# A change to a kernel

A Trainium2 kernel in raw Bass. Each change is traced through the code before it is run; then its result is given, and at the end why.

## The inputs

The reference program's inputs, by name, type and shape:

~~~text
x: float32 [12500, 16]
src: int32 [412500]
dst: int32 [412500]
edge_attr_8: float32 [412500, 8]
edge_weight1: float32 [412500, 1]
L0_gnn_edge_w: float32 [3, 8, 256]
L0_gnn_edge_b: float32 [3, 256]
L0_gnn_root_w: float32 [3, 16, 16]
L0_gnn_root_b: float32 [3, 16]
L0_gnn_bn_gamma: float32 [2, 16]
L0_gnn_bn_beta: float32 [2, 16]
L0_gnn_pred_w: float32 [16, 16]
L0_gnn_pred_b: float32 [16]
L1_gnn_W: float32 [16, 16]
L1_gnn_b: float32 [16]
~~~

## The kernel

This version passes the check below. Parts that the changes do not touch are left out, as marked.

~~~python
import numpy as np
# ... lines 2 to 8 stand in the diff
P = 128
N, D, EF, E, LAYERS = 12500, 16, 8, 412500, 3
FB = EF + 1
ROW = FB * D
NB = -(-N // P)
NPAD = NB * P
LAST = N - (NB - 1) * P
T = 26
CHUNKS = 124
STREAM = T * CHUNKS
EPAD = P * STREAM
SLOTS = 2
GB = 7
# ... lines 22 to 31 stand in the diff
def build(nc, io):
    ctx = ExitStack()
    def sb(name, shape, dt=F32):
        return ctx.enter_context(nc.sbuf_tensor(name, shape, dt))
    def sem(name):
        return Count(ctx.enter_context(nc.semaphore(name)))
    def slots(make, name, *a):
        return [make(f"{name}{s}", *a) for s in range(SLOTS)]
    with ctx:
# ... lines 41 to 46 stand in the diff
        dst = sb("dst", [P, STREAM], I32)
        same = sb("same", [P, STREAM])
        x = sb("x_res", [P, NB, D])
        h = sb("h", [P, NB, D])
        agg = sb("agg", [P, NB, D])
        root = sb("root", [P, NB, D])
        tmp = sb("tmp", [P, NB, D])
        ident = sb("ident", [P, P])
# ... lines 55 to 60 stand in the diff
        gamma = sb("gamma", [P, LAYERS - 1, D])
        beta = sb("beta", [P, LAYERS - 1, D])
        ends_i = sb("ends_i", [P, NB], I32)
        has = sb("has", [P, NB])
        cnt = sb("cnt", [P, NB])
        cum = sb("cum", [P, NB])
        tot = sb("tot", [P, NB])
# ... lines 68 to 73 stand in the diff
        head_lo = sb("head_lo", [P, P])
        head_hi = sb("head_hi", [P, NB])
        head_lo_i = sb("head_lo_i", [P, 2], I32)
        row_i = sb("row_i", [D, 3, P], I32)
# ... lines 78 to 81 left out
        carry = sb("carry", [P, D + 1])
        carry_hi = sb("carry_hi", [P, NB, D])
        idx = slots(sb, "idx", [P, T], I32)
        G = slots(sb, "gathered", [P, T, ROW])
# ... lines 86 to 101 stand in the diff
        s_free = slots(sem, "s_free")
        s_idx = slots(sem, "s_idx")
        s_run = slots(sem, "s_run")
        s_runfree = slots(sem, "s_runfree")
        s_step = sem("s_step")
        s_hot = slots(sem, "s_hot")
        s_hotfree = slots(sem, "s_hotfree")
        s_hs = slots(sem, "s_hs")
        s_tr = slots(sem, "s_tr")
        s_hT = slots(sem, "s_hT")
# ... lines 112 to 117 stand in the diff
        s_tab = sem("s_tab")
        s_out = sem("s_out")
        tick = {e: sem(f"s_tick_{e}") for e in ("pool", "act", "dve", "pe", "sp")}
        programs = {e: [] for e in ("sync", "gpsimd", "scalar", "vector", "tensor")}
        def on(engine):
            return programs[engine].append
        def gate(eng, who, s, value):
            eng.wait_ge(s.sem, value)
            eng.sem_inc(tick[who].sem, 1)
        def bump(s, n=1):
            s.n += n
            return s.n
# ... lines 130 to 136 stand in the diff
                e.dma_start(tile[tuple(slice(None) for _ in shape)], ap).then_inc(s_in.sem, 16)
        on("sync")(sync_start)
        bump(s_in, 16 * len(loads))
        IN_ALL = s_in.n
        def step(e, ins):
            ins.then_inc(s_step.sem, 1)
            s_step.n += 1
            e.wait_ge(s_step.sem, s_step.n)
        def tt(e, out, a, b, op):
            return e.tensor_tensor(out, a, b, op)
        INIT_ALL = 3 + 2 * SLOTS
        def vector_start(e):
            e.memset(ones[:, :], 1.0).then_inc(s_init.sem, 1)
            e.memset(zeros[:, :], 0.0).then_inc(s_init.sem, 1)
            for s in range(SLOTS):
                e.memset(hs[s][:, :], 1.0).then_inc(s_init.sem, 1)
                e.memset(run[s][:, :, :], 0.0).then_inc(s_init.sem, 1)
                e.memset(G[s][:, 0, 0:1], 0.0).then_inc(s_free[s].sem, 1)
            e.memset(carry[:, D:D + 1], 1.0).then_inc(s_init.sem, 1)
            e.wait_ge(s_in.sem, IN_ALL)
            e.wait_ge(s_init.sem, INIT_ALL)
# ... lines 158 to 170 left out
            step(e, e.tensor_scalar(head_hi[:, :], lanes[:, 0:NB], edge_m[:, 1:2], None, ALU.is_equal))
            rf, rpl, rpf = (row_i[:, k, :] for k in range(3))
            tt(e, row_m[:, 0, :], rf, rpl, ALU.is_equal)
            step(e, tt(e, row_m[:, 1, :], rpf, rpl, ALU.is_equal))
# ... lines 175 to 181 stand in the diff
                    e.sem_inc(c.sem, 1)
            on(engine)(f)
            for c in counts:
                c.n = 1
# ... lines 186 to 192 stand in the diff
        def spread(t):
            return t.unsqueeze(2).to_broadcast([P, NB, D])
        def norm_relu():
# ... lines 196 to 199 left out
            def vec(e):
                step(e, e.tensor_reduce(stat[:, :], x[:, :, :], AX.X, ALU.add))
                step(e, e.tensor_scalar(stat[:, :], stat[:, :], 1.0 / D, None, ALU.mult))
                step(e, tt(e, h[:, :, :], x[:, :, :], spread(stat[:, :]), ALU.subtract))
                step(e, tt(e, tmp[:, :, :], h[:, :, :], h[:, :, :], ALU.mult))
                step(e, e.tensor_reduce(stat2[:, :], tmp[:, :, :], AX.X, ALU.add))
                e.tensor_scalar(stat2[:, :], stat2[:, :], 1.0 / D, LN_EPS, ALU.mult,
                                ALU.add).then_inc(s_v.sem, 1)
                e.wait_ge(s_a.sem, a0 + 1)
                step(e, e.reciprocal(stat2[:, :], stat[:, :]))
                step(e, tt(e, tmp[:, :, :], h[:, :, :], spread(stat2[:, :]), ALU.mult))
                step(e, e.tensor_scalar(h[:, :, :], tmp[:, :, :], 0.0, None, ALU.max))
            on("vector")(vec)
            def act(e):
                e.wait_ge(s_v.sem, v0)
                e.activation(stat[:, :], stat2[:, :], ACT.Sqrt).then_inc(s_a.sem, 1)
            on("scalar")(act)
# ... lines 217 to 223 stand in the diff
                 dict(hs=s_hs, tr=s_tr, hT=s_hT, mm=s_mm, rows=s_rows, rf=s_rowsfree).items()}
            per_bank = 512 // width if width * GB > 512 else GB
            pieces = [(k, min(per_bank, GB - k)) for k in range(0, GB, per_bank)]
            store_sems = slots(sem, f"s_store{len(programs['sync'])}_") if store else None
            def act(e):
                e.wait_ge(s_v.sem, v_ready)
                with e.Fori(0, GROUPS // SLOTS) as i:
                    for s in range(SLOTS):
                        gate(e, "act", s_tr[s], i + b["tr"][s])
                        hf = h[:, :, :].rearrange("p b d -> p (b d)")
                        e.copy(hs[s][:, 0:GB * D],
                               hf[:, bass.ds((i * SLOTS + s) * GB * D, GB * D)]).then_inc(s_hs[s].sem, 1)
                    for s in range(SLOTS):
                        gate(e, "act", s_tr[s], i + b["tr"][s] + 1)
                        gate(e, "act", s_mm[s], i + b["mm"][s])
                        e.copy(hT[s][:, :], pT[s][0:GB * D + 1, 0:P]).then_inc(s_hT[s].sem, 1)
            on("scalar")(act)
            def pe(e):
                if wait_weights is not None:
                    e.wait_ge(wait_weights[0].sem, wait_weights[1])
                with e.Fori(0, GROUPS // SLOTS) as i:
                    for s in range(SLOTS):
                        gate(e, "pe", s_hs[s], i + b["hs"][s] + 1)
                        e.transpose(pT[s][0:GB * D + 1, 0:P], hs[s][:, :], ident[:, :]).then_inc(s_tr[s].sem, 1)
                    for s in range(SLOTS):
                        gate(e, "pe", s_hT[s], i + b["hT"][s] + 1)
                        gate(e, "pe", s_rows[s], i + b["rows"][s])
                        for n, (k, m) in enumerate(pieces):
                            ins = e.matmul(pY[s][:, n, 0:m * width], hT[s][:, :],
                                           weights[:, k * width:(k + m) * width], start=True, stop=True)
                        ins.then_inc(s_mm[s].sem, 1)
            on("tensor")(pe)
            def vec(e):
                with e.Fori(0, GROUPS // SLOTS) as i:
                    for s in range(SLOTS):
                        gate(e, "dve", s_mm[s], i + b["mm"][s] + 1)
                        if store:
                            gate(e, "dve", s_rowsfree[s], i + b["rf"][s])
                        for n, (k, m) in enumerate(pieces):
                            ps = pY[s][:, n, 0:m * width].rearrange("p (b c) -> p b c", c=width)
                            ins = out_fn(e, s, ps, i * SLOTS + s, k, m)
                        ins.then_inc(s_rows[s].sem, 1)
            on("vector")(vec)
            it = GROUPS // SLOTS
            if store:
                def sp(e):
                    with e.Fori(0, it) as i:
# ... lines 271 to 274 left out
                        for s in range(SLOTS):
                            gate(e, "sp", store_sems[s], i * 16 + 16)
                            e.sem_inc(s_rowsfree[s].sem, 1)
                    e.sem_inc(s_tab.sem, 1)
                on("sync")(sp)
                bump(s_tab)
# ... lines 281 to 287 stand in the diff
                for c, v in ready.get("act", ()):
                    e.wait_ge(c.sem, v)
# ... lines 290 to 297 stand in the diff
                    e.wait_ge(c.sem, v)
                with e.Fori(0, iters) as i:
                    for s in range(SLOTS):
                        gate(e, "pool", s_idx[s], i + b_idx[s] + 1)
                        for t in range(steps):
                            e.indirect_dma_start(
                                out=G[s][:, t, 0:width], out_offset=None, in_=table[:, :],
# ... lines 305 to 409 stand in the diff
            return v
        def node_ends():
            p0, v0 = s_p.n, s_v.n
            hf = [c.n for c in s_hotfree]
            bump(s_p)
            bump(s_v, 2)
            def vec1(e):
                for s in range(SLOTS):
                    e.wait_ge(s_hotfree[s].sem, hf[s])
                e.tensor_copy(cnt[:, :], pC[:, 0:NB]).then_inc(s_v.sem, 1)
                e.wait_ge(s_p.sem, p0 + 1)
# ... lines 421 to 426 left out
                e.tensor_copy(ends_i[:, :], cum[:, :]).then_inc(s_v.sem, 1)
            on("vector")(vec1)
            def pe(e):
                e.wait_ge(s_v.sem, v0 + 1)
                e.matmul(pC[:, NB:2 * NB], ones[:, :], cnt[:, :], start=True, stop=True)
                e.matmul(pC[:, 2 * NB:3 * NB], upper[:, :], cnt[:, :], start=True, stop=True
                         ).then_inc(s_p.sem, 1)
            on("tensor")(pe)
            return v0 + 2
        def nodes(name, is_max, ends_ready):
# ... lines 437 to 442 left out
            def vec_carry(e):
                e.wait_ge(s_run[(CHUNKS - 1) % SLOTS].sem, run_v)
                e.tensor_copy(state[:, :], run_last[:, T - 1, :]).then_inc(s_v.sem, 1)
                e.wait_ge(s_p.sem, p0 + 1)
# ... lines 447 to 456 left out
                e.memset(sink[:, :], 0.0).then_inc(s_v.sem, 1)
                e.wait_ge(s_p.sem, p0 + 2)
                step(e, e.tensor_copy(carry[:, 0:D], pT[1][:, 0:D]))
                e.tensor_tensor(carry_hi[:, :, :], head_hi[:, :].unsqueeze(2).to_broadcast([P, NB, D]),
                                carry[:, 0:D].unsqueeze(1).to_broadcast([P, NB, D]),
                                ALU.mult).then_inc(s_v.sem, 1)
            on("vector")(vec_carry)
            rows_b = [c.n for c in s_rows]
            def pe(e):
                e.wait_ge(s_v.sem, v0 + 1)
                e.transpose(pT[0][0:D, 0:P], state[:, :], ident[:, :]).then_inc(s_p.sem, 1)
                e.wait_ge(s_v.sem, v0 + 2)
                e.transpose(pT[1][:, 0:D], carry_row[:, :], ident[0:D, 0:D]).then_inc(s_p.sem, 1)
                e.wait_ge(s_v.sem, v0 + 3)
                for s in range(SLOTS):
                    e.wait_ge(s_rows[s].sem, rows_b[s])
                flat = carry_hi[:, :, :].rearrange("p b d -> p (b d)")
                w = NB * D // 4
                for k in range(4):
                    e.matmul(pY[k // 2][:, k % 2, 0:w], head_lo[:, :], flat[:, k * w:(k + 1) * w],
                             start=True, stop=True)
# ... lines 478 to 491 stand in the diff
                tflat = tmp[:, :, :].rearrange("p b d -> p (b d)")
                w = NB * D // 4
                if is_max:
                    step(e, e.tensor_scalar(stat[:, :], pY[0][:, 2, 0:NB], BIG, -BIG, ALU.mult, ALU.add))
                    for k in range(4):
                        ins = e.tensor_copy(tflat[:, k * w:(k + 1) * w], pY[k // 2][:, k % 2, 0:w])
# ... lines 498 to 500 left out
                else:
                    for k in range(4):
                        ins = tt(e, tflat[:, k * w:(k + 1) * w], flat[:, k * w:(k + 1) * w],
# ... lines 504 to 507 left out
        def batch_norm(layer):
# ... lines 509 to 517 left out
            def vec(e):
                step(e, tt(e, agg[:, :, :], agg[:, :, :], root[:, :, :], ALU.add))
                pads_to_zero(e, agg)
                e.tensor_reduce(bn[:, 0, :], agg[:, :, :].rearrange(per_feature), AX.X, ALU.add
                                ).then_inc(s_v.sem, 1)
                e.wait_ge(s_p.sem, p0 + 1)
# ... lines 524 to 527 left out
                e.tensor_reduce(bn[:, 0, :], tmp[:, :, :].rearrange(per_feature), AX.X, ALU.add
                                ).then_inc(s_v.sem, 1)
                e.wait_ge(s_p.sem, p0 + 2)
                e.tensor_scalar(bn[:, 1, :], pT[0][:, 0:D], 1.0 / N, BN_EPS, ALU.mult, ALU.add
                                ).then_inc(s_v.sem, 1)
# ... lines 533 to 539 left out
            def pe(e):
                for k in range(2):
                    e.wait_ge(s_v.sem, v0 + 1 + k)
                    e.matmul(pT[0][:, 0:D], ones[:, :], bn[:, 0, :], start=True, stop=True
                             ).then_inc(s_p.sem, 1)
            on("tensor")(pe)
            def act(e):
                e.wait_ge(s_v.sem, v0 + 3)
                e.activation(bn[:, 2, :], bn[:, 1, :], ACT.Sqrt).then_inc(s_a.sem, 1)
            on("scalar")(act)
            publish_h()
        norm_relu()
# ... lines 552 to 562 stand in the diff
            def conv_out(e, s, ps, g, k, m):
                e.tensor_copy(rows[s][:, k:k + m, :], ps[:, :, 0:ROW])
# ... lines 565 to 574 stand in the diff
            if layer < LAYERS - 1:
                batch_norm(layer)
            else:
# ... lines 578 to 587 left out
        all_rows = [c.n for c in s_rows]
        def order_x(e):
            for s in range(SLOTS):
                e.wait_ge(s_rows[s].sem, all_rows[s])
# ... lines 592 to 597 stand in the diff
            e.dma_start(max_table.rearrange("(b p) c -> p b c", p=P), h[:, :, :]).then_inc(max_stored.sem, 16)
        on("sync")(store_h)
# ... lines 600 to 606 stand in the diff
        on("vector")(take_agg)
        publish_h()
        node_product(lin_w[:, 1, :], D, residual_out, False)
        done = [c.n for c in s_rows]
        def write_out(e):
            for s in range(SLOTS):
                e.wait_ge(s_rows[s].sem, done[s])
            e.dma_start(io["out"], x[:, :, :]).then_inc(s_out.sem, 16)
# ... lines 615 to 627 left out
def kernel(**inputs):
    import concourse.bacc as _bacc
    from concourse.bass_utils import run_bass_kernel_spmd as _run
    def streams(a, fill):
        a = np.asarray(a).reshape(E, -1)
        out = np.full((EPAD, a.shape[1]), fill, a.dtype)
        out[:E] = a
        return out.reshape(P, -1)
# ... lines 636 to 642 left out
    dst = streams(f["dst"], NPAD - 1)
# ... lines 644 to 649 left out
    conv_w = []
    for layer in range(LAYERS):
# ... lines 652 to 658 left out
    order = np.arange(P)
    arrays = {
        "src": streams(f["src"], 0), "dst": dst, "attr": streams(f["edge_attr_8"], 0),
        "weight": streams(f["edge_weight1"], 0),
# ... lines 663 to 668 stand in the diff
        "gamma": np.broadcast_to(f["L0_gnn_bn_gamma"], (P, LAYERS - 1, D)),
        "beta": np.broadcast_to(f["L0_gnn_bn_beta"], (P, LAYERS - 1, D)),
        "borders": np.stack([first, last, prev_last, next_first], axis=1),
# ... lines 672 to 675 left out
    io = {k[3:]: nc.dram_tensor(k, v.shape, mybir.dt.from_np(v.dtype), kind="ExternalInput").ap()
          for k, v in arrays.items()}
    io["out"] = nc.dram_tensor("out", (P, NB, D), F32, kind="ExternalOutput").ap()
    build(nc, io)
    got = _run(nc, [arrays], core_ids=[0]).results[0]["out"]
    return np.asarray(got).transpose(1, 0, 2).reshape(NPAD, D)[:N]
~~~

## The check

Each version is built for the chip and then run in the instruction-level simulator with its race detector on. The run must end, and the outputs must be finite and agree with the reference within bounds. A version can fail by a data race, a semaphore race, a deadlock, NaN or inf, wrong values, a read of memory that it has not written, or a refusal by the build. The simulator fills memory that was never written with NaN and refuses most reads of bytes that still belong to an earlier tile. The race detector takes semaphore waits and drains, with what follows from them, as order. Queue order serves between TensorE's matmuls and transposes, except in the row-tile case below; on another engine it does not order a compute instruction's write after an earlier compute instruction's read, whatever the distance. It also counts as data races, when nothing orders them, two engines on one PSUM bank and 32-partition quadrant, reads included; two matmuls from different row tiles of one tiling mode into one bank and quadrant; and two Pool instructions in which different Q7 cores both read or both write the same 16 partitions, the cores being counted from each operand's start partition. A wait on an engine's compute instruction covers its earlier compute instructions. Most reads of SBUF or PSUM bytes last written under another tensor's name are refused, padding included.

## Change 1, to the kernel above

~~~diff
--- before.py
+++ after.py
@@ -2,7 +2,7 @@
 import concourse.bass as bass
 from concourse import mybir
 from contextlib import ExitStack
-F32, BF16, I32 = mybir.dt.float32, mybir.dt.bfloat16, mybir.dt.int32
+F32, BF16, F16, I32 = mybir.dt.float32, mybir.dt.bfloat16, mybir.dt.float16, mybir.dt.int32
 ALU = mybir.AluOpType
 ACT = mybir.ActivationFunctionType
 AX = mybir.AxisListType
@@ -22,10 +22,16 @@
 GROUPS = NB // GB
 CW = ROW + D
 PER_BANK = 512 // CW
+TP = 7
+TG = T - TP
+QUARTERS = 4
+FARS = -(-NB // QUARTERS)
+PE_EDGES = TP * P
+FAR = 2.0 ** 126
 BIG = 1.5e38
 LN_EPS = BN_EPS = 1e-5
 assert EPAD >= E and E > (P - 1) * STREAM and GROUPS * GB == NB and GROUPS % SLOTS == 0
-assert CHUNKS % SLOTS == 0
+assert CHUNKS % SLOTS == 0 and CHUNKS <= P and TP == GB and FARS * D <= 512
 class Count:
     def __init__(self, sem):
         self.sem, self.n = sem, 0
@@ -41,6 +47,8 @@
         conv_table = nc.dram_tensor("conv_table", (NPAD, ROW), F32, kind="Internal").ap()
         max_table = nc.dram_tensor("max_table", (NPAD, D), F32, kind="Internal").ap()
         scanned = nc.dram_tensor("scanned", (EPAD, D), F32, kind="Internal").ap()
+        key_rows = nc.dram_tensor("key_rows", (CHUNKS, PE_EDGES), F16, kind="Internal").ap()
+        far_rows = nc.dram_tensor("far_rows", (CHUNKS, PE_EDGES), F16, kind="Internal").ap()
         conv_rows = conv_table.rearrange("(b p) c -> p b c", p=P)
         scanned_rows = scanned.rearrange("(p t) c -> p (t c)", p=P)
         src = sb("src", [P, STREAM], I32)
@@ -55,6 +63,7 @@
         upper = sb("upper", [P, P])
         ones = sb("ones", [P, P])
         lanes = sb("lanes", [P, P])
+        lanes_b = sb("lanes_b", [P, P], BF16)
         real = sb("real", [P, 1])
         conv_w = sb("conv_w", [GB * D + 1, GB * CW])
         lin_w = sb("lin_w", [GB * D + 1, 2, GB * D])
@@ -68,6 +77,7 @@
         stat = sb("stat", [P, NB])
         stat2 = sb("stat2", [P, NB])
         bn = sb("bn", [P, 4, D])
+        sink = sb("sink", [P, 1])
         zeros = sb("zeros", [P, P], BF16)
         edge_i = sb("edge_i", [P, 4], I32)
         edge_m = sb("edge_m", [P, 6])
@@ -86,16 +96,29 @@
         attr = slots(sb, "attr", [P, T, EF])
         msg = sb("msg", [P, T, D])
         run = slots(sb, "run", [P, T, D])
-        dst_lo = slots(sb, "dst_lo", [P, T], I32)
-        dst_hi = slots(sb, "dst_hi", [P, T], I32)
+        dst_i = slots(sb, "dst_i", [P, 2, T], I32)
+        dst_b = slots(sb, "dst_b", [P, 2, T], BF16)
         hot_lo = slots(sb, "hot_lo", [P, T, P], BF16)
         hot_hi = slots(sb, "hot_hi", [P, T, NB], BF16)
+        parts = [sb(f"part{k}", [P, FARS * QUARTERS, D], BF16) for k in range(3)]
+        quarter_lane = sb("quarter_lane", [P, QUARTERS])
+        far_mask = sb("far_mask", [FARS, FARS, D], BF16)
+        keys = slots(sb, "keys", [P, PE_EDGES], F16)
+        fars = slots(sb, "fars", [FARS, PE_EDGES], F16)
+        hot_key = slots(sb, "hot_key", [P, QUARTERS, PE_EDGES], BF16)
+        not_far = slots(sb, "not_far", [FARS, PE_EDGES], BF16)
+        xe = slots(sb, "xe", [P, TP * D])
+        xeT = sb("xeT", [TP * D, P])
+        pe_src = sb("pe_src", [CHUNKS, PE_EDGES], I32)
+        pe_tmp = sb("pe_tmp", [CHUNKS, PE_EDGES], I32)
         hs = slots(sb, "hs", [P, GB * D + 1])
         hT = slots(sb, "hT", [GB * D + 1, P])
         rows = slots(sb, "rows", [P, GB, ROW])
         pT = [ctx.enter_context(nc.psum_tensor(f"pT{s}", [P, 512], F32)) for s in range(SLOTS)]
         pY = [ctx.enter_context(nc.psum_tensor(f"pY{s}", [P, 3, 512], F32)) for s in range(SLOTS)]
         pC = pT[1]
+        pE = pY[0]
+        pG = [pY[1][:, k, 0:FARS * D] for k in range(2)]
         s_in = sem("s_in")
         s_w = sem("s_w")
         s_init = sem("s_init")
@@ -112,6 +135,14 @@
         s_mm = slots(sem, "s_mm")
         s_rows = slots(sem, "s_rows")
         s_rowsfree = slots(sem, "s_rowsfree")
+        s_keys = sem("s_keys")
+        s_hotk = slots(sem, "s_hotk")
+        s_gath = sem("s_gath")
+        s_pick = sem("s_pick")
+        s_xt = sem("s_xt")
+        s_xeT = sem("s_xeT")
+        s_prod = sem("s_prod")
+        s_rowsG = slots(sem, "s_rowsG")
         s_v = sem("s_v")
         s_p = sem("s_p")
         s_a = sem("s_a")
@@ -130,7 +161,8 @@
         loads = [(src, io["src"]), (dst, io["dst"]), (x, io["x"]), (ident, io["ident"]),
                  (upper, io["upper"]), (lanes, io["lanes"]), (real, io["real"]),
                  (lin_w, io["lin_w"]), (gamma, io["gamma"]), (beta, io["beta"]),
-                 (edge_i, io["borders"]), (row_i, io["borders_row"]), (conv_w, io["conv_w"][0])]
+                 (edge_i, io["borders"]), (pe_src, io["pe_src"]),
+                 (quarter_lane, io["quarter_lane"]), (far_mask, io["far_mask"]), (row_i, io["borders_row"]), (conv_w, io["conv_w"][0])]
         def sync_start(e):
             for tile, ap in loads:
                 shape = list(tile.shape)
@@ -175,7 +207,22 @@
             step(e, tt(e, row_m[:, 2, :], row_m[:, 0, :], row_m[:, 1, :], ALU.mult))
             e.tensor_scalar(row_m[:, 3, :], row_m[:, 0, :], BIG, -BIG, ALU.mult, ALU.add)
             step(e, e.tensor_scalar(row_m[:, 4, :], row_m[:, 2, :], BIG, -BIG, ALU.mult, ALU.add))
+            e.tensor_copy(lanes_b[:, :], lanes[:, :])
+            for part in parts:
+                e.memset(part[:, NB:FARS * QUARTERS, :], 0.0)
+            step(e, e.tensor_scalar(pe_tmp[:, :], pe_src[:, :], QUARTERS * P - 1, None, ALU.bitwise_and))
+            step(e, e.tensor_copy(keys[0][0:CHUNKS, :], pe_tmp[:, :]))
+            step(e, e.tensor_scalar(pe_tmp[:, :], pe_src[:, :], 9, None, ALU.logical_shift_right))
+            e.tensor_copy(keys[1][0:CHUNKS, :], pe_tmp[:, :]).then_inc(s_v.sem, 1)
         on("vector")(vector_start)
+        bump(s_v)
+        def sync_keys(e):
+            e.wait_ge(s_v.sem, 1)
+            for ap, half in ((key_rows, keys[0]), (far_rows, keys[1])):
+                e.dma_start(ap, half[0:CHUNKS, :]).then_inc(s_keys.sem, 16)
+            e.wait_ge(s_keys.sem, 32)
+        on("sync")(sync_keys)
+        assert QUARTERS * P == 1 << 9
         def credits(name, engine, counts):
             def f(e):
                 for c in counts:
@@ -186,7 +233,10 @@
         for c in s_free:
             c.n = 1
         credits("sp", "sync", s_runfree + s_rowsfree)
-        credits("pe", "tensor", s_tr + s_mm + s_hotfree)
+        credits("pe", "tensor", s_tr + s_mm + s_hotfree + [s_prod])
+        credits("act", "scalar", s_rowsG)
+        credits("dve", "vector", [s_pick, s_pick])
+        s_pick.n = 2
         credits("dve", "vector", s_rows)
         for c in s_rows:
             c.n = 1
@@ -217,7 +267,7 @@
             publish_h()
         def publish_h():
             bump(s_v)
-            on("vector")(lambda e: e.tensor_copy(tmp[:, 0, 0:1], h[:, 0, 0:1]).then_inc(s_v.sem, 1))
+            on("vector")(lambda e: e.memset(sink[:, :], 0.0).then_inc(s_v.sem, 1))
         def node_product(weights, width, out_fn, store, wait_weights=None):
             v_ready = s_v.n
             b = {k: [c.n for c in cs] for k, cs in
@@ -281,7 +331,7 @@
             for cs in (s_hs, s_tr, s_hT, s_mm, s_rows) + ((s_rowsfree,) if store else ()):
                 for c in cs:
                     bump(c, it)
-        def gather(name, indices, ready, table, width, steps, iters, vec_chunk, extra_ready=None):
+        def gather(name, indices, ready, table, width, steps, stride, iters, vec_chunk=None, act_after=None):
             got = slots(sem, f"s_got_{name}")
             b_free, b_idx = [c.n for c in s_free], [c.n for c in s_idx]
             def act(e):
@@ -290,8 +340,10 @@
                 with e.Fori(0, iters) as i:
                     for s in range(SLOTS):
                         gate(e, "act", s_free[s], i + b_free[s])
-                        e.copy(idx[s][:, 0:steps], indices[:, bass.ds((i * SLOTS + s) * steps, steps)]
+                        e.copy(idx[s][:, 0:steps], indices[:, bass.ds((i * SLOTS + s) * stride, steps)]
                                ).then_inc(s_idx[s].sem, 1)
+                        if act_after is not None:
+                            act_after(e, i, s)
             on("scalar")(act)
             def pool(e):
                 for c, v in ready.get("pool", ()):
@@ -305,105 +357,274 @@
                                 in_offset=bass.IndirectOffsetOnAxis(ap=idx[s][:, t:t + 1], axis=0)
                             ).then_inc(got[s].sem, 16)
             on("gpsimd")(pool)
-            def vec(e):
-                base = s_step.n
-                per = [0]
-                def chain(ins):
-                    ins.then_inc(s_step.sem, 1)
-                    per[0] += 1
-                    return per[0]
-                with e.Fori(0, iters) as i:
-                    PER = vec_chunk.steps * SLOTS
-                    def order(ins):
-                        k = chain(ins)
-                        gate(e, "dve", s_step, base + i * PER + k)
-                    for s in range(SLOTS):
-                        gate(e, "dve", got[s], (i + 1) * (16 * steps))
-                        vec_chunk(e, i, s, order)
-                    assert per[0] == PER, (per[0], PER)
-                s_step.n += PER * iters
-            on("vector")(vec)
+            if vec_chunk is not None:
+                def vec(e):
+                    with e.Fori(0, iters) as i:
+                        for s in range(SLOTS):
+                            gate(e, "dve", got[s], (i + 1) * (16 * steps))
+                            vec_chunk(e, i, s)
+                on("vector")(vec)
             for c in s_free + s_idx:
                 bump(c, iters)
-        def edges(name, table, width, attr_dram, attr_width, ready, is_max, count):
+            return got
+        def edges(name, table, width, attr_dram, attr_width, ready, is_max, count, v_parts):
             iters = CHUNKS // SLOTS
-            b_free, b_run, b_rf = ([c.n for c in cs] for cs in (s_free, s_run, s_runfree))
-            b_hot, b_hf = ([c.n for c in cs] for cs in (s_hot, s_hotfree))
+            b_free, b_run, b_rf, b_hot, b_hf, b_hotk, b_rg = (
+                [c.n for c in cs] for cs in (s_free, s_run, s_runfree, s_hot, s_hotfree, s_hotk, s_rowsG))
+            b_gath, b_pick, b_xt, b_xeT, b_prod = (c.n for c in (s_gath, s_pick, s_xt, s_xeT, s_prod))
             loaded = slots(sem, f"s_attr_{name}")
+            keyed = slots(sem, f"s_keyed_{name}")
             stored = slots(sem, f"s_stored_{name}")
+            HEAD = 3
+            def load_keys(e, n, s):
+                e.dma_start(keys[s][:, :], key_rows[bass.ds(n, 1), :].to_broadcast([P, PE_EDGES])
+                            ).then_inc(keyed[s].sem, 16)
+                e.dma_start(fars[s][:, :], far_rows[bass.ds(n, 1), :].to_broadcast([FARS, PE_EDGES])
+                            ).then_inc(keyed[s].sem, 16)
+            def sp_pair(e, i, more_keys):
+                for s in range(SLOTS):
+                    gate(e, "sp", s_free[s], i + b_free[s])
+                    e.dma_start(attr[s][:, :, 0:attr_width].rearrange("p t f -> p (t f)")
+                                if attr_width == EF else attr1[s],
+                                attr_dram[:, bass.ds((i * SLOTS + s) * T * attr_width, T * attr_width)]
+                                ).then_inc(loaded[s].sem, 16)
+                    if more_keys:
+                        gate(e, "sp", s_hotk[s], i + b_hotk[s] + 1)
+                        load_keys(e, i * SLOTS + s + SLOTS, s)
+                for s in range(SLOTS):
+                    gate(e, "sp", s_run[s], i + b_run[s] + 1)
+                    e.dma_start(scanned_rows[:, bass.ds((i * SLOTS + s) * T * D, T * D)],
+                                run[s][:, :, :].rearrange("p t d -> p (t d)")).then_inc(stored[s].sem, 16)
+                for s in range(SLOTS):
+                    gate(e, "sp", stored[s], i * 16 + 16)
+                    e.sem_inc(s_runfree[s].sem, 1)
             def sp(e):
-                with e.Fori(0, iters) as i:
-                    for s in range(SLOTS):
-                        gate(e, "sp", s_free[s], i + b_free[s])
-                        e.dma_start(attr[s][:, :, 0:attr_width].rearrange("p t f -> p (t f)")
-                                    if attr_width == EF else attr1[s],
-                                    attr_dram[:, bass.ds((i * SLOTS + s) * T * attr_width, T * attr_width)]
-                                    ).then_inc(loaded[s].sem, 16)
-                    for s in range(SLOTS):
-                        gate(e, "sp", s_run[s], i + b_run[s] + 1)
-                        e.dma_start(scanned_rows[:, bass.ds((i * SLOTS + s) * T * D, T * D)],
-                                    run[s][:, :, :].rearrange("p t d -> p (t d)")).then_inc(stored[s].sem, 16)
-                    for s in range(SLOTS):
-                        gate(e, "sp", stored[s], i * 16 + 16)
-                        e.sem_inc(s_runfree[s].sem, 1)
+                for s in range(SLOTS):
+                    if b_hotk[s]:
+                        e.wait_ge(s_hotk[s].sem, b_hotk[s])
+                    load_keys(e, s, s)
+                with e.Fori(0, iters - 1) as i:
+                    sp_pair(e, i, True)
+                sp_pair(e, iters - 1, False)
                 e.sem_inc(s_tab.sem, 1)
             on("sync")(sp)
             bump(s_tab)
-            def chunk(e, i, s, order):
-                c = i * SLOTS + s
+            def after(i, s):
+                return (i, 1) if s == 0 else (i + 1, 0)
+            def pe_step(e, i, s, j):
+                g = s * TP + j
+                bank = g % 2
+                gate(e, "pe", s_pick, i * (SLOTS * TP) + (b_pick + g - 1))
+                for q in range(QUARTERS):
+                    for k, part in enumerate(parts):
+                        view = part[:, :, :].rearrange("p (r q) d -> p q r d", q=QUARTERS)[:, q]
+                        e.matmul(pG[bank], hot_key[s][:, q, j * P:(j + 1) * P], view,
+                                 start=(q == 0 and k == 0), stop=False)
+                e.matmul(pG[bank], not_far[s][:, j * P:(j + 1) * P], far_mask[:, :, :],
+                         start=False, stop=True).then_inc(s_gath.sem, 1)
+            def pe_body(e, i, s, more, counted):
+                o = 1 - s
+                ni, ns = after(i, s)
+                n = i * SLOTS + s
+                for j in range(HEAD, TP):
+                    pe_step(e, i, s, j)
+                if more:
+                    gate(e, "pe", s_hotk[ns], ni + (b_hotk[ns] + 1))
+                    pe_step(e, ni, ns, 0)
+                if not is_max:
+                    gate(e, "pe", s_pick, n * TP + (TP + b_pick))
+                    e.transpose(pT[0][0:TP * D, 0:P], xe[s][:, :], ident[:, :]).then_inc(s_xt.sem, 1)
+                if more:
+                    pe_step(e, ni, ns, 1)
+                if not is_max:
+                    gate(e, "pe", s_xeT, n + (1 + b_xeT))
+                    gate(e, "pe", s_rowsG[o], i + (b_rg[o] + s))
+                    wv = conv_w[0:TP * D, :].rearrange("p (b c) -> p b c", c=CW)
+                    for k, m in PE_PIECES:
+                        ins = e.matmul(pE[:, k // PER_BANK, 0:m * ROW], xeT[:, :], wv[:, k:k + m, 0:ROW],
+                                       start=True, stop=True)
+                    ins.then_inc(s_prod.sem, 1)
+                if counted:
+                    pe_count(e, i - 1, s)
+                if more:
+                    pe_step(e, ni, ns, 2)
+            def pe_count(e, i, s):
+                gate(e, "pe", s_hot[s], i + (b_hot[s] + 1))
+                for t in range(T):
+                    ins = e.matmul(pC[:, 0:NB], hot_lo[s][:, t, :], hot_hi[s][:, t, :],
+                                   start=False, stop=False, skip_group_check=True)
+                ins.then_inc(s_hotfree[s].sem, 1)
+            rows_taken = [c.n for c in s_rows]
+            def pe(e):
+                e.wait_ge(s_v.sem, v_parts)
+                for s in range(SLOTS):
+                    e.wait_ge(s_rows[s].sem, rows_taken[s])
+                if count:
+                    e.wait_ge(s_init.sem, INIT_ALL)
+                    e.matmul(pC[:, 0:NB], zeros[:, :], zeros[:, 0:NB], start=True, stop=False,
+                             skip_group_check=True).then_inc(s_p.sem, 1)
+                e.wait_ge(s_hotk[0].sem, b_hotk[0] + 1)
+                for j in range(HEAD):
+                    pe_step(e, 0, 0, j)
+                for s in range(SLOTS):
+                    pe_body(e, 0, s, True, False)
+                with e.Fori(1, iters - 1) as i:
+                    for s in range(SLOTS):
+                        pe_body(e, i, s, True, count)
+                for s in range(SLOTS):
+                    pe_body(e, iters - 1, s, s == 0, count)
+                if count:
+                    for s in range(SLOTS):
+                        pe_count(e, iters - 1, s)
+            on("tensor")(pe)
+            if count:
+                bump(s_p)
+                for cc in s_hot + s_hotfree:
+                    bump(cc, iters)
+            def act_rows(e, i, s):
+                n = i * SLOTS + s
+                if is_max:
+                    gate(e, "act", s_pick, n * TP + (TP + b_pick))
+                    e.copy(G[s][:, TG:T, 0:D], xe[s][:, :].rearrange("p (t d) -> p t d", d=D)
+                           ).then_inc(s_rowsG[s].sem, 1)
+                    return
+                gate(e, "act", s_xt, n + (1 + b_xt))
+                gate(e, "act", s_prod, n + b_prod)
+                e.copy(xeT[:, :], pT[0][0:TP * D, 0:P]).then_inc(s_xeT.sem, 1)
+                gate(e, "act", s_prod, n + (1 + b_prod))
+                for k, m in PE_PIECES:
+                    ins = e.copy(G[s][:, TG + k:TG + k + m, :],
+                                 pE[:, k // PER_BANK, 0:m * ROW].rearrange("p (t c) -> p t c", c=ROW))
+                ins.then_inc(s_rowsG[s].sem, 1)
+            def hots(e, i, s):
+                gate(e, "dve", keyed[s], i * 32 + 32)
+                for q in range(QUARTERS):
+                    e.tensor_scalar(hot_key[s][:, q, :], keys[s][:, :], quarter_lane[:, q:q + 1], None,
+                                    ALU.is_equal)
+                e.tensor_scalar(not_far[s][:, :], fars[s][:, :], quarter_lane[0:FARS, 0:1], -FAR,
+                                ALU.not_equal, ALU.mult).then_inc(s_hotk[s].sem, 1)
+            def pick(e, i, s, j):
+                g = s * TP + j
+                gate(e, "dve", s_gath, i * (SLOTS * TP) + (b_gath + g + 1))
+                e.tensor_reduce(xe[s][:, j * D:(j + 1) * D], pG[g % 2].rearrange("p (r d) -> p d r", d=D),
+                                AX.X, ALU.max).then_inc(s_pick.sem, 1)
+            MARKS = (1 if is_max else 3) + (2 if count else 0)
+            base = [0]
+            def body(e, i, s, hot, pick_next, pick_head, got):
+                n = i * SLOTS + s
+                ni, ns = after(i, s)
+                marks = [0]
+                def mark(ins):
+                    ins.then_inc(s_step.sem, 1)
+                    marks[0] += 1
+                    return marks[0]
+                def need(k):
+                    gate(e, "dve", s_step, n * MARKS + (base[0] + k))
+                def pick_rest(j):
+                    if pick_next:
+                        pick(e, ni, ns, j)
+                def pick_first(j):
+                    if pick_head:
+                        pick(e, i + 1, s, j)
+                if hot:
+                    hots(e, i + 1, s)
+                pick_rest(3)
+                gate(e, "dve", got[s], i * (16 * TG) + 16 * TG)
                 gate(e, "dve", loaded[s], i * 16 + 16)
                 g = G[s]
                 if is_max:
-                    tt(e, msg[:, :, :], g[:, :, 0:D], attr1[s].unsqueeze(2).to_broadcast([P, T, D]),
-                       ALU.mult).then_inc(s_free[s].sem, 1)
-                    order(e.memset(sink[:, :], 0.0))
+                    pick_rest(4)
+                    gate(e, "dve", s_rowsG[s], i + (b_rg[s] + 1))
+                    m_all = mark(tt(e, msg[:, :, :], g[:, :, 0:D],
+                                    attr1[s].unsqueeze(2).to_broadcast([P, T, D]), ALU.mult))
+                    pick_rest(5)
+                    need(m_all)
+                    e.sem_inc(s_free[s].sem, 1)
+                    pick_rest(6)
                 else:
-                    g4 = g[:, :, 0:EF * D].rearrange("p t (f d) -> p t f d", d=D)
-                    order(tt(e, g4, g4, attr[s][:, :, :].unsqueeze(3).to_broadcast([P, T, EF, D]), ALU.mult))
-                    e.tensor_reduce(msg[:, :, :], g[:, :, :].rearrange("p t (f d) -> p t d f", d=D),
-                                    AX.X, ALU.add).then_inc(s_free[s].sem, 1)
-                    order(e.memset(sink[:, :], 0.0))
+                    def product(a, b):
+                        g4 = g[:, a:b, 0:EF * D].rearrange("p t (f d) -> p t f d", d=D)
+                        return mark(tt(e, g4, g4, attr[s][:, a:b, :].unsqueeze(3).to_broadcast(
+                            [P, b - a, EF, D]), ALU.mult))
+                    def total(a, b):
+                        return e.tensor_reduce(msg[:, a:b, :], g[:, a:b, :].rearrange(
+                            "p t (f d) -> p t d f", d=D), AX.X, ALU.add)
+                    half = T // 2
+                    m_a = product(0, half)
+                    pick_rest(4)
+                    gate(e, "dve", s_rowsG[s], i + (b_rg[s] + 1))
+                    m_b = product(half, T)
+                    pick_rest(5)
+                    need(m_a)
+                    total(0, half)
+                    pick_rest(6)
+                    need(m_b)
+                    m_all = mark(total(half, T))
+                    pick_first(0)
+                    need(m_all)
+                    e.sem_inc(s_free[s].sem, 1)
                 gate(e, "dve", s_runfree[s], i + b_rf[s])
-                flags = same[:, bass.ds(c * T, T)]
+                flags = same[:, bass.ds(n * T, T)]
                 for d in range(D):
                     ins = e.tensor_tensor_scan(run[s][:, :, d], flags, msg[:, :, d],
                                                run[1 - s][:, T - 1, d:d + 1],
                                                ALU.add if is_max else ALU.mult,
                                                ALU.max if is_max else ALU.add)
-                ins.then_inc(s_run[s].sem, 1)
-                order(e.memset(sink[:, :], 0.0))
+                    if d == D - 1:
+                        ins.then_inc(s_run[s].sem, 1)
+                    if d == D // 2 and not is_max:
+                        pick_first(1)
+                if is_max:
+                    pick_first(0)
+                    pick_first(1)
+                pick_first(2)
                 if count:
                     gate(e, "dve", s_hotfree[s], i + b_hf[s])
-                    dchunk = dst[:, bass.ds(c * T, T)]
-                    e.tensor_scalar(dst_lo[s][:, :], dchunk, P - 1, None, ALU.bitwise_and)
-                    order(e.tensor_scalar(dst_hi[s][:, :], dchunk, 7, None, ALU.logical_shift_right))
-                    tt(e, hot_lo[s][:, :, :], dst_lo[s][:, :].unsqueeze(2).to_broadcast([P, T, P]),
-                       lanes[:, :].unsqueeze(1).to_broadcast([P, T, P]), ALU.is_equal)
-                    tt(e, hot_hi[s][:, :, :], dst_hi[s][:, :].unsqueeze(2).to_broadcast([P, T, NB]),
-                       lanes[:, 0:NB].unsqueeze(1).to_broadcast([P, T, NB]), ALU.is_equal
-                       ).then_inc(s_hot[s].sem, 1)
-            chunk.steps = (2 if is_max else 3) + (1 if count else 0)
-            if count:
-                def pe(e):
-                    e.wait_ge(s_init.sem, INIT_ALL)
-                    e.matmul(pC[:, 0:NB], zeros[:, :], zeros[:, 0:NB], start=True, stop=False,
-                             skip_group_check=True).then_inc(s_p.sem, 1)
-                    with e.Fori(0, iters) as i:
-                        for s in range(SLOTS):
-                            gate(e, "pe", s_hot[s], i + b_hot[s] + 1)
-                            for t in range(T):
-                                ins = e.matmul(pC[:, 0:NB], hot_lo[s][:, t, :], hot_hi[s][:, t, :],
-                                               start=False, stop=False, skip_group_check=True)
-                            ins.then_inc(s_hotfree[s].sem, 1)
-                on("tensor")(pe)
-                bump(s_p)
-                for cc in s_hot + s_hotfree:
-                    bump(cc, iters)
-            gather(name, src, ready, table, width, T, iters, chunk)
-            for cc in s_run + s_runfree:
+                    dchunk = dst[:, bass.ds(n * T, T)]
+                    e.tensor_scalar(dst_i[s][:, 0, :], dchunk, P - 1, None, ALU.bitwise_and)
+                    need(mark(e.tensor_scalar(dst_i[s][:, 1, :], dchunk, 7, None, ALU.logical_shift_right)))
+                    need(mark(e.tensor_copy(dst_b[s][:, :, :], dst_i[s][:, :, :])))
+                    for k, hot_t, w in ((0, hot_lo[s], P), (1, hot_hi[s], NB)):
+                        ins = tt(e, hot_t[:, :, :], dst_b[s][:, k, :].unsqueeze(2).to_broadcast([P, T, w]),
+                                 lanes_b[:, 0:w].unsqueeze(1).to_broadcast([P, T, w]), ALU.is_equal)
+                    ins.then_inc(s_hot[s].sem, 1)
+                gate(e, "dve", s_run[s], i + (b_run[s] + 1))
+                assert marks[0] == MARKS
+            got = gather(name, src, ready, table, width, TG, T, iters, None, act_rows)
+            def vec(e):
+                base[0] = s_step.n
+                for s in range(SLOTS):
+                    hots(e, 0, s)
+                for j in range(TP):
+                    pick(e, 0, 0, j)
+                for j in range(HEAD):
+                    pick(e, 0, 1, j)
+                with e.Fori(0, iters - 1) as i:
+                    for s in range(SLOTS):
+                        body(e, i, s, True, True, True, got)
+                body(e, iters - 1, 0, False, True, False, got)
+                body(e, iters - 1, 1, False, False, False, got)
+                s_step.n += MARKS * CHUNKS
+            on("vector")(vec)
+            for cc in s_run + s_runfree + s_hotk + s_rowsG:
                 bump(cc, iters)
+            for cc in (s_gath, s_pick):
+                bump(cc, CHUNKS * TP)
+            if not is_max:
+                for cc in (s_xt, s_xeT, s_prod):
+                    bump(cc, CHUNKS)
+        PE_PIECES = [(k, min(PER_BANK, TP - k)) for k in range(0, TP, PER_BANK)]
+        def parts_of_h():
+            v = bump(s_v)
+            def vec(e):
+                step(e, e.tensor_copy(parts[0][:, 0:NB, :], h[:, :, :]))
+                step(e, tt(e, tmp[:, :, :], h[:, :, :], parts[0][:, 0:NB, :], ALU.subtract))
+                step(e, e.tensor_copy(parts[1][:, 0:NB, :], tmp[:, :, :]))
+                step(e, tt(e, tmp[:, :, :], tmp[:, :, :], parts[1][:, 0:NB, :], ALU.subtract))
+                e.tensor_copy(parts[2][:, 0:NB, :], tmp[:, :, :]).then_inc(s_v.sem, 1)
+            on("vector")(vec)
+            return v
         attr1 = [a[:, :, :].rearrange("p t f -> p (t f)")[:, 0:T] for a in attr]
-        sink = sb("sink", [P, 1])
         def hand_over_vec():
             v = bump(s_v)
             on("vector")(lambda e: e.memset(sink[:, :], 0.0).then_inc(s_v.sem, 1))
@@ -478,14 +699,12 @@
                 e.matmul(pY[0][:, 2, 0:NB], head_lo[:, :], head_hi[:, :], start=True, stop=True
                          ).then_inc(s_p.sem, 1)
             on("tensor")(pe)
-            def chunk(e, i, s, order):
+            def chunk(e, i, s):
                 flat = agg[:, :, :].rearrange("p b d -> p (b d)")
                 e.tensor_copy(flat[:, bass.ds((i * SLOTS + s) * GB * D, GB * D)].rearrange("p (b d) -> p b d", d=D),
                               G[s][:, 0:GB, 0:D]).then_inc(s_free[s].sem, 1)
-                order(e.memset(sink[:, :], 0.0))
-            chunk.steps = 1
             gather(name, ends_i, {"act": [(s_v, ends_ready)], "pool": [(s_tab, tab)]},
-                   scanned, D, GB, GROUPS // SLOTS, chunk)
+                   scanned, D, GB, GB, GROUPS // SLOTS, chunk)
             def vec_fix(e):
                 e.wait_ge(s_p.sem, p0 + 3)
                 flat = agg[:, :, :].rearrange("p b d -> p (b d)")
@@ -552,11 +771,10 @@
         ends_ready = None
         for layer in range(LAYERS):
             if layer:
-                mm = [c.n for c in s_mm]
+                prod = s_prod.n
                 nxt = layer
-                def load_w(e, mm=mm, nxt=nxt):
-                    for s in range(SLOTS):
-                        e.wait_ge(s_mm[s].sem, mm[s])
+                def load_w(e, prod=prod, nxt=nxt):
+                    e.wait_ge(s_prod.sem, prod)
                     e.dma_start(conv_w[:, :], io["conv_w"][nxt]).then_inc(s_w.sem, 16)
                 on("sync")(load_w)
                 bump(s_w, 16)
@@ -565,10 +783,11 @@
                 flat = root[:, :, :].rearrange("p b d -> p (b d)")
                 return e.tensor_copy(flat[:, bass.ds(g * (GB * D) + k * D, m * D)].rearrange(
                     "p (b d) -> p b d", d=D), ps[:, :, ROW:CW])
+            v_parts = parts_of_h()
             node_product(conv_w, CW, conv_out, True,
                          (s_w, s_w.n) if layer else (s_in, IN_ALL))
             edges(f"conv{layer}", conv_table, ROW, io["attr"], EF, {"pool": [(s_tab, s_tab.n)],
-                  "act": [(s_in, IN_ALL)]}, False, layer == 0)
+                  "act": [(s_in, IN_ALL)]}, False, layer == 0, v_parts)
             if layer == 0:
                 ends_ready = node_ends()
             nodes(f"end{layer}", False, ends_ready)
@@ -592,6 +811,7 @@
         on("vector")(order_x)
         norm_relu()
         h_ready = s_v.n
+        v_parts = parts_of_h()
         max_stored = sem("s_max_table")
         def store_h(e):
             e.wait_ge(s_v.sem, h_ready)
@@ -600,7 +820,7 @@
         def to_max(e):
             step(e, e.tensor_scalar(same[:, :], same[:, :], BIG, -BIG, ALU.mult, ALU.add))
         on("vector")(to_max)
-        edges("max", max_table, D, io["weight"], 1, {"pool": [(max_stored, 16)]}, True, False)
+        edges("max", max_table, D, io["weight"], 1, {"pool": [(max_stored, 16)]}, True, False, v_parts)
         nodes("end_max", True, ends_ready)
         def take_agg(e):
             step(e, e.tensor_copy(h[:, :, :], agg[:, :, :]))
@@ -663,6 +883,10 @@
         "x": x.reshape(NB, P, D).transpose(1, 0, 2),
         "ident": np.eye(P, dtype=np.float32),
         "upper": (order[:, None] <= order[None, :]).astype(np.float32),
+        "quarter_lane": (order[:, None] + P * np.arange(QUARTERS)).astype(np.float32),
+        "far_mask": np.eye(FARS, dtype=np.float32).astype(mybir.dt.np(BF16))[:, :, None].repeat(D, 2),
+        "pe_src": streams(f["src"], 0).reshape(P, CHUNKS, T)[:, :, TG:].transpose(1, 2, 0).reshape(
+            CHUNKS, PE_EDGES),
         "lanes": np.broadcast_to(order.astype(np.float32), (P, P)),
         "real": (order < LAST).astype(np.float32)[:, None],
         "lin_w": lin_w, "conv_w": np.stack(conv_w),
~~~

### Trace

**Step 1. Hunks in order.**
- Constants: `TP=7`, `TG=19`, `QUARTERS=4`, `FARS=25`, `PE_EDGES=896`, `FAR=2**126`.
- DRAM `key_rows`, `far_rows`. SBUF `lanes_b`, `sink` (moved up), `dst_i`, `dst_b`, `parts`, `quarter_lane`, `far_mask`, `keys`, `fars`, `hot_key`, `not_far`, `xe`, `xeT`, `pe_src`, `pe_tmp`.
- PSUM aliases `pE = pY[0]`, `pG` = banks 0 and 1 of `pY[1]`. Eight new semaphore names.
- `vector_start` splits the indices; `sync_keys` stores them; credits are added.
- `publish_h` becomes a memset of `sink`.
- `gather` gains `stride`, `act_after`, and loses its `order` chain.
- `edges` is rewritten: 19 rows of each chunk come by DMA, 7 by TensorE.
- The `nodes` chunk loses `order(e.memset(sink...))`.
- `load_w` waits on `s_prod`; `parts_of_h` is called for each layer and for the max pass; the host adds arrays.

**Step 2. Arithmetic of the one-hot gather.** `key = src & 511`, `r = src >> 9`, at most 12499>>9 = 24, inside FARS = 25. `quarter_lane[p,q] = p + 128q`, and `parts` is viewed as "(r q)", so block b = 4r+q matches. Float16 holds 0 to 511 exactly. Every wrong r receives -2^126 through `far_mask`, and the max picks the right one. Three bf16 parts carry an fp32 value closely. Columns 98 and 99 of `parts` are zeroed in `vector_start`. `pe_src` columns are j*128+p, as `hot_key` slices them. Values hold.

**Step 3. Operands and space.** A `pG` output is 25*16 = 400 columns, under 512. `pE` pieces are (0,3), (3,3), (6,1): at most 432 columns, banks 0, 1, 2. The `not_far` matmul has K=25 against K=128 in the same bank; these are different tiling modes and ordered on one queue. VectorE reads PSUM as a single tensor input. Whether the conv bias row matters for dropped row 112 of `conv_w` lies in omitted lines.

Additions per partition: hot_key 14336, keys, fars, not_far 3584 each, parts 9600, pe_src and pe_tmp 7168, the rest about 2700, so about 44.5 KB. The visible earlier tensors come to roughly 160.5 KB. The total is near 207,100 of about 212,800 bytes, with a few small omitted tiles estimated in it; it seems to fit.

**Step 4. pG banks.** Does step G overwrite a bank still being reduced? `gate(e, "pe", s_pick, i*14 + (b_pick + g - 1))` with b_pick = 2: for G=0 the wait is 1 (credits give 2); for G=2 it is 3, so pick 0 is done; for G=867 it is 868, so pick 865 is done, the last one on that bank. A pass has 868 steps, so parity survives into the next pass. `rows_taken` covers VectorE's reads by node_product.

**Step 5. Can the pipeline deadlock?** DVE prologue: hots for chunks 0 and 1, picks of chunk 0, then of chunk 1 up to step 2. PE emits chunk 1's step 2 in `pe_body(0,0)`, after the product, which needs `s_rowsG[1] >= 1` (credit) and xeT from ACT (`s_prod >= 1`, credit). It proceeds.

Middle chunk n: body(n) picks 3..6 of n+1 and 0..2 of n+2. Step (n+2,2) follows product n+1, whose ACT work needs `s_free` from body(n-1), and `pe_count(n-1)`, which needs `s_hot` from body(n-1). Both are past. `s_hotk` for n+2 is raised at the top of body(n). The hotfree gate in body(n) needs count n-2, made in pe_body(n).

Last: body(122) has no hots or first picks; body(123) has no picks at all; PE closes with two counts. On SP, keys for n+2 wait for the hots of n and are loaded ahead of the run gates. No cycle appears.

**Step 6. Reuse hazards in the edge pass.** `hot_key[s]` is rewritten for n+2 after pick (n,6), whose `s_gath` wait covers PE's reads. `xe[s]` is rewritten after `s_rowsG` of chunk n, reached only after the transpose (or the ACT copy). `xeT` waits for the previous product; `pE` for the previous rowsG. `msg` is rewritten only after `gate(e, "dve", s_run[s], i + (b_run[s] + 1))` at the previous body's end. `keys` are reloaded after `s_hotk`, and `keyed` is waited at its full 32. The in-place products are read by `total` after `need(m_a)` and `need(m_b)`.

**Step 7. publish_h and parts.** The memset of `sink` completes after earlier VectorE work, so its increment still covers `h`. In `parts_of_h` each dependent operation is a `step`; the final read of `tmp` is followed by many waits before `tmp` is written again. `load_w` waits for all products, and those follow node_product's matmuls on the PE queue.

**Step 8. The removed wait in nodes.** What waited with `order(e.memset(sink[:, :], 0.0))`? Its gate on `s_step` covered the preceding copy into `agg`. Now each chunk only does `e.tensor_copy(flat[...], G[s]...).then_inc(s_free[s].sem, 1)`. There are 14 groups, i = 0..6, each 112 columns wide.

Which copies are known complete when the loop ends? The last gate, `got[1]` for i=6, follows `s_idx`, which follows `s_free[1]` raised by the copy of (5,1), group 11. So groups 0..11 are ordered. Groups 12 and 13, columns 1344..1567, have only `s_free`, and VectorE does not wait on it.

**Step 9. The reader.** `vec_fix` starts with `e.wait_ge(s_p.sem, p0 + 3)`. PE raises that after `s_v >= v0 + 3`, set in `vec_carry` before the gather, so it says nothing about these copies. In the non-max branch the next operations are `tt(e, tflat[...], flat[:, k*w:(k+1)*w], ...)` with w = 392. For k=3 it reads 1176..1567, which includes both groups. Three tt operations lie between, and no wait. The lines of `vec_fix` that the non-max branch runs up to that read are printed, except the end of the `tt` call, which is left out.

In the max branch a `step` on `stat` comes first and covers the copies; the three conv layers lack it.

**Step 10. Does queue order close it?** The Trainium skill (VectorE perf modes) says a same-engine read after write is not made safe by the drain. It adds that one intervening operation removed the stale read in measurement, so silicon would probably return right data. The check takes waits and drains as order and grants queue order to TensorE. It names write-after-read explicitly for other engines, so how it treats a distant read-after-write stays slightly open. This kernel waits in comparable places: `order_x` makes VectorE wait on its own `s_rows`, and `need(m_a)` is kept with other operations between.

**Step 11. Weighing.** The edge pipeline, PSUM sharing and values close. The one open place is `agg` groups 12 and 13, first met in layer 0's `nodes`, the same on every schedule. The forecast is a data race on `agg`, with some doubt because three VectorE operations stand between.

Verdict before the run: it fails with a data race (chance of passing: 40 in 100).

### Result

The version failed with a data race.

~~~text
RaceCondition: Single-core race (core 0)
READ(agg) without proper synchronization with prior op WRITE(agg) which is DVE instruction #4749, but this READ is only synchronized with DVE instructions through #4748.
Prior Instruction I-2546 : DVE TensorCopy out=[dt.float32@agg_set:R[DVE_tmp_2555][[1568, 128], [1, 112]]] in=[dt.float32@gathered0_set:[[3744, 128], [144, 7], [1, 16]]]  update:S[s_free0]++1
Current Instruction I-2576 : DVE TensorTensor out=[dt.float32@tmp_set+1176:[[1568, 128], [1, 392]]] in=[dt.float32@agg_set+1176:[[1568, 128], [1, 392]], dt.float32@pY1_set+512:[[1536, 128], [1, 392]]] op=AluOpType.add  update:S[s_step]++1
~~~

## Trying a fix

Steps 8 and 9 found this fault. `gathered0` and `update:S[s_free0]++1` make the prior write, #4749, slot 0's copy of group 12. Order stops at #4748. The reader at `tmp_set+1176` is k=3. A completion wait must stand before `vec_fix` reads, also covering group 13.

~~~diff
--- before.py
+++ after.py
@@ -707,4 +707,5 @@
                    scanned, D, GB, GB, GROUPS // SLOTS, chunk)
             def vec_fix(e):
+                step(e, e.memset(sink[:, :], 0.0))
                 e.wait_ge(s_p.sem, p0 + 3)
                 flat = agg[:, :, :].rearrange("p b d -> p (b d)")
~~~

The memset follows all fourteen copies on VectorE, so waiting for its increment covers groups 12 and 13 in every pass. `step` raises `s_step.n` itself, and `edges` takes `base[0]` later, so counts agree. The last write of `sink` is already covered by a wait, and no space is added. The risk is a second fault in later layers or the max pass, which the stopped run need not have reached; the trace found none. Chance of passing: 82 in 100.

The patched version passed the check.

The run confirms that one completion wait ahead of `vec_fix` closes the race; the patched version was not run on a chip. The patch cures the fault: VectorE now waits for a `memset` behind all the copies. In the max branch the later `step` on `stat` already gave that order. The chunks stay free of their own gates.

## Why change 1 failed

The deciding rule is the check's: it takes waits and drains as order and grants queue order between TensorE instructions, so a VectorE read after a VectorE write needs a wait. Before the change, the gate on `s_step` behind each chunk's `memset` of `sink` gave it. The Trainium skill's VectorE page says that the pipeline drain after each operation gives no such order, but reports that one intervening operation removed the stale read; three `tt` stand here, so likely only the checker objects.

The trace in hindsight. Steps 8 and 9 decided it, and both hold. The message names group 12's copy; group 13, the other one that Step 8 lists, it does not name.

Step 10's doubt about a distant read after write is settled: the three `tt` operations between, with group 13's copy as a fourth for the write that the message names, do not satisfy the check. Step 11's "layer 0" is likely, not printed. Step 3's space total included estimated, omitted tiles; the program was built, and the patched version keeps the same tiles. Step 3 also left the bias row to omitted lines, and the values of the patched version agree with the reference. The patched version clears the edge pipeline under this check, and no second fault showed.

To carry over. When a dummy instruction with a semaphore gate is removed from a loop, list what that gate ordered, and check whether every trip, the last of each slot included, is still waited on before its output is read.
